# Splitting the hidden-activation rounding between the Scalar and Vector engines, and reordering the start-up work (reach transpose, tile counts, first FFN weight load)

A Trainium2 kernel in raw Bass, reviewed for correctness before it was run.

## The reference

~~~python
import numpy as np
import jax
import jax.numpy as jnp
def _softmax(x, axis=-1):
    return jax.nn.softmax(x, axis=axis)
def _gelu(x):
    return jax.nn.gelu(x, approximate=True)
def _silu(x):
    return jax.nn.silu(x)
def _sigmoid(x):
    return jax.nn.sigmoid(x)
def _layernorm(x, axis=-1, eps=1e-05):
    m = jnp.mean(x, axis=axis, keepdims=True)
    v = jnp.var(x, axis=axis, keepdims=True)
    return (x - m) / jnp.sqrt(v + eps)
def _scatter_add(tgt, idx, src, axis=0):
    return tgt.at[idx].add(src)
def _segment_sum(src, seg, n):
    return jax.ops.segment_sum(src, seg, n)
kernel_name = 'mk_xattn_ffn_d1_seqx_r2_8ded20'
def setup_inputs(seed: int=0):
    np.random.seed(seed)
    _w = jnp.asarray
    def _rec_inputs():
        import jax
        import jax.numpy as jnp
        _rk = jax.random.key(seed)
        x = 7.22e-05 + 1 * jax.random.normal(jax.random.fold_in(_rk, 1), (8, 100, 512), jnp.float32)
        _lenS = 100 - jax.random.randint(jax.random.fold_in(_rk, 7), (8,), 0, max(1, 100 // 4) + 1, jnp.int32)
        _lenS2 = 722 - jax.random.randint(jax.random.fold_in(_rk, 8), (8,), 0, max(1, 722 // 4) + 1, jnp.int32)
        _ctx_1024P = jax.random.normal(jax.random.fold_in(_rk, 11), (8, 16, 512), jnp.float32)
        _ctx_1024c = jax.random.dirichlet(jax.random.fold_in(_rk, 511), 0.3 * jnp.ones((16,), jnp.float32), (8, 722))
        _ctx_1024t = jnp.einsum('bsk,bkd->bsd', _ctx_1024c, _ctx_1024P)
        _ctx_1024t = _ctx_1024t * jax.lax.rsqrt(jnp.mean(jnp.square(_ctx_1024t)) + 1e-12) * 0.953939
        ctx_1024 = -1.39393e-06 + 0.999914 * (_ctx_1024t + 0.3 * jax.random.normal(jax.random.fold_in(_rk, 611), (8, 722, 512), jnp.float32))
        _validS = jnp.arange(100)[None, :] < _lenS[:, None]
        _validS2 = jnp.arange(722)[None, :] < _lenS2[:, None]
        _causal = jnp.tril(jnp.ones((100, 100), dtype=bool))
        mask_BxS2_ik0 = jnp.where(jnp.broadcast_to(_validS2[:, :], (8, 722)), 0, 1).astype(jnp.int32)
        return (x, ctx_1024, mask_BxS2_ik0)
    x, ctx_1024, mask_BxS2_ik0 = _rec_inputs()
    def _L0_xattn_setup():
        import jax, jax.numpy as jnp
        import numpy as np
        EMBED_DIM = 512
        N_HEAD = 16
        HEAD_DIM = EMBED_DIM // N_HEAD
        key = jax.random.key(seed)
        ks = jax.random.split(key, 12)
        B, T, S, C = (8, 512, 256, EMBED_DIM)
        scale = 1.0 / np.sqrt(C)
        x = jax.random.normal(ks[0], (B, T, C), dtype=jnp.float32)
        context = jax.random.normal(ks[1], (B, S, C), dtype=jnp.float32)
        context_mask = jax.random.randint(ks[2], (B, S), 0, 2, dtype=jnp.int32)
        context_mask = context_mask.at[:, 0].set(1)
        Wq = jax.random.normal(ks[3], (C, C), dtype=jnp.float32) * scale
        bq = jnp.zeros((C,), dtype=jnp.float32)
        Wk = jax.random.normal(ks[4], (C, C), dtype=jnp.float32) * scale
        bk = jnp.zeros((C,), dtype=jnp.float32)
        Wv = jax.random.normal(ks[5], (C, C), dtype=jnp.float32) * scale
        bv = jnp.zeros((C,), dtype=jnp.float32)
        Wp = jax.random.normal(ks[6], (C, C), dtype=jnp.float32) * scale
        bp = jnp.zeros((C,), dtype=jnp.float32)
        return {'x': x, 'context': context, 'context_mask': context_mask, 'Wq': Wq, 'bq': bq, 'Wk': Wk, 'bk': bk, 'Wv': Wv, 'bv': bv, 'Wp': Wp, 'bp': bp}
    _L0_xattn_all = _L0_xattn_setup()
    _L0_xattn_in = {k: v for k, v in _L0_xattn_all.items() if k in ('Wq', 'bq', 'Wk', 'bk', 'Wv', 'bv', 'Wp', 'bp')}
    del _L0_xattn_all
    def _L0_ffn_setup():
        import jax, jax.numpy as jnp
        import numpy as np
        HIDDEN = 512
        INNER = 2048
        def _weight_quant(w):
            scale = 1.0 / jnp.clip(jnp.mean(jnp.abs(w)), 1e-05)
            wq = jnp.clip(jnp.round(w * scale), -1.0, 1.0) / scale
            return w + jax.lax.stop_gradient(wq - w)
        def _act_quant(x):
            scale = 127.0 / jnp.clip(jnp.max(jnp.abs(x), axis=-1, keepdims=True), 1e-05)
            xq = jnp.clip(jnp.round(x * scale), -128.0, 127.0) / scale
            return x + jax.lax.stop_gradient(xq - x)
        def _bitlinear(x, w):
            return jnp.einsum('bsi,oi->bso', _act_quant(x), _weight_quant(w))
        key = jax.random.key(seed)
        k0, k1, k2, k3 = jax.random.split(key, 4)
        x = jax.random.normal(k0, (4, 1024, HIDDEN), dtype=jnp.float32)
        w_gate = jax.random.normal(k1, (INNER, HIDDEN), dtype=jnp.float32) / np.sqrt(HIDDEN)
        w_up = jax.random.normal(k2, (INNER, HIDDEN), dtype=jnp.float32) / np.sqrt(HIDDEN)
        w_down = jax.random.normal(k3, (HIDDEN, INNER), dtype=jnp.float32) / np.sqrt(INNER)
        return {'x': x, 'w_gate': w_gate, 'w_up': w_up, 'w_down': w_down}
    _L0_ffn_all = _L0_ffn_setup()
    _L0_ffn_in = {k: v for k, v in _L0_ffn_all.items() if k in ('w_gate', 'w_up', 'w_down')}
    del _L0_ffn_all
    return {'x': x, 'ctx_1024': ctx_1024, 'mask_BxS2_ik0': mask_BxS2_ik0, 'L0_xattn_Wq': _L0_xattn_in['Wq'], 'L0_xattn_bq': _L0_xattn_in['bq'], 'L0_xattn_Wk': _L0_xattn_in['Wk'], 'L0_xattn_bk': _L0_xattn_in['bk'], 'L0_xattn_Wv': _L0_xattn_in['Wv'], 'L0_xattn_bv': _L0_xattn_in['bv'], 'L0_xattn_Wp': _L0_xattn_in['Wp'], 'L0_xattn_bp': _L0_xattn_in['bp'], 'L0_ffn_w_gate': _L0_ffn_in['w_gate'], 'L0_ffn_w_up': _L0_ffn_in['w_up'], 'L0_ffn_w_down': _L0_ffn_in['w_down']}
def reference(x, ctx_1024, mask_BxS2_ik0, L0_xattn_Wq, L0_xattn_bq, L0_xattn_Wk, L0_xattn_bk, L0_xattn_Wv, L0_xattn_bv, L0_xattn_Wp, L0_xattn_bp, L0_ffn_w_gate, L0_ffn_w_up, L0_ffn_w_down):
    import jax
    import jax.numpy as jnp
    def _L0_xattn_ref(x, context, context_mask, Wq, bq, Wk, bk, Wv, bv, Wp, bp):
        import jax, jax.numpy as jnp
        import numpy as np
        EMBED_DIM = 512
        N_HEAD = 16
        HEAD_DIM = EMBED_DIM // N_HEAD
        B, T, C = x.shape
        S = context.shape[1]
        H, D = (N_HEAD, HEAD_DIM)
        q = (jnp.einsum('btc,oc->bto', x, Wq) + bq).reshape(B, T, H, D).transpose(0, 2, 1, 3)
        k = (jnp.einsum('bsc,oc->bso', context, Wk) + bk).reshape(B, S, H, D).transpose(0, 2, 1, 3)
        v = (jnp.einsum('bsc,oc->bso', context, Wv) + bv).reshape(B, S, H, D).transpose(0, 2, 1, 3)
        att = jnp.einsum('bhtd,bhsd->bhts', q, k) * (1.0 / jnp.sqrt(jnp.float32(D)))
        mask = context_mask[:, None, None, :]
        att = jnp.where(mask == 0, -jnp.inf, att)
        att = jax.nn.softmax(att, axis=-1)
        att = jnp.nan_to_num(att, nan=0.0)
        y = jnp.einsum('bhts,bhsd->bhtd', att, v)
        y = y.transpose(0, 2, 1, 3).reshape(B, T, C)
        y = jnp.einsum('btc,oc->bto', y, Wp) + bp
        return y
    def _L0_ffn_ref(x, w_gate, w_up, w_down):
        import jax, jax.numpy as jnp
        import numpy as np
        HIDDEN = 512
        INNER = 2048
        def _weight_quant(w):
            scale = 1.0 / jnp.clip(jnp.mean(jnp.abs(w)), 1e-05)
            wq = jnp.clip(jnp.round(w * scale), -1.0, 1.0) / scale
            return w + jax.lax.stop_gradient(wq - w)
        def _act_quant(x):
            scale = 127.0 / jnp.clip(jnp.max(jnp.abs(x), axis=-1, keepdims=True), 1e-05)
            xq = jnp.clip(jnp.round(x * scale), -128.0, 127.0) / scale
            return x + jax.lax.stop_gradient(xq - x)
        def _bitlinear(x, w):
            return jnp.einsum('bsi,oi->bso', _act_quant(x), _weight_quant(w))
        gate = jax.nn.silu(_bitlinear(x, w_gate))
        up = _bitlinear(x, w_up)
        return _bitlinear(gate * up, w_down)
    x = x + _L0_xattn_ref(_layernorm(x, axis=-1), ctx_1024, mask_BxS2_ik0, L0_xattn_Wq, L0_xattn_bq, L0_xattn_Wk, L0_xattn_bk, L0_xattn_Wv, L0_xattn_bv, L0_xattn_Wp, L0_xattn_bp)
    x = x + _L0_ffn_ref(_layernorm(x, axis=-1), L0_ffn_w_gate, L0_ffn_w_up, L0_ffn_w_down)
    return x
_drawn_inputs = setup_inputs
def setup_inputs(seed=0):
    import zlib
    import numpy as np
    out = dict(_drawn_inputs(seed))
    spreads = {'L0_xattn_bq': (0.0, 0.315),
     'L0_xattn_bk': (0.0, 0.8),
     'L0_xattn_bv': (0.0, 0.1),
     'L0_xattn_bp': (0.0, 0.1)}
    factors = {}
    for name, (base, spread) in spreads.items():
        noise = np.random.default_rng([zlib.crc32(name.encode()), seed]).standard_normal(out[name].shape)
        drawn = base * np.exp(spread * noise) if base else spread * noise
        out[name] = jnp.asarray(drawn.astype(out[name].dtype))
    for name, factor in factors.items():
        out[name] = (out[name] * factor).astype(out[name].dtype)
    return out
~~~

## The kernel before

This version passed the check below.

Parts that the change does not touch are left out, as marked.

~~~python
from contextlib import ExitStack
import numpy as np
import concourse.bass as bass
from concourse import mybir
F32 = mybir.dt.float32
BF16 = mybir.dt.bfloat16
I32 = mybir.dt.int32
ALU = mybir.AluOpType
ACT = mybir.ActivationFunctionType
AX = mybir.AxisListType
P = 128
ROUND = 1.5 * 2.0 ** 23
MASKED = -1e30
LEAST_MAX = -1e20
EPS = 1e-5
def xattn_ffn(nc, x, ctx_t, mask, wq_t, bq, wk_t, bk, wv_t, bv, wp_t, bp, wg_t, wu_t, wd_t, out):
    B, T, C = x.shape
    KT_N = C // P
    S_PAD = ctx_t.shape[2]
    S = S_PAD - P
    D = 32
    H = C // D
    G = H // 4
    INNER = wg_t.shape[1]
    NC = INNER // 512
    IK = INNER // P
    W_ELEMS = KT_N * INNER
    HALF = W_ELEMS // 2
    ABS_PARTS = 8
    ABS_PART = W_ELEMS // ABS_PARTS
    PARTS = 16
    PART = W_ELEMS // PARTS
    MAX_TILES = -(-S // P)
    SOFTMAX_SCALE = 1.0 / float(np.sqrt(np.float32(D)))
    DV = D + 1
    SLOTS = 3
    PAIRS = (B - 2) // 2
    assert B == 2 * PAIRS + 2 and PAIRS == 3
    with ExitStack() as ctx:
        def sb(name, shape, dt=F32):
            return ctx.enter_context(nc.sbuf_tensor(name, shape, dt))
        def sem(name):
            return ctx.enter_context(nc.semaphore(name))
# ... lines 44 to 46 left out
        wp = sb("wp", [P, KT_N, C])
        ffw = [sb(f"ffw{m}", [P, W_ELEMS]) for m in range(3)]
        tern = [w[:, 0:HALF].bitcast(BF16) for w in ffw]
        tern_tmp = sb("tern_tmp", [P, 2, PART], BF16)
        x_all = sb("x_all", [T, B, C])
# ... lines 52 to 79 left out
        mask_add_more = sb("mask_add_more", [1, P], BF16)
        info = sb("info", [1, 3 * B], I32)
        info_f = sb("info_f", [1, 3 * B])
        reach = sb("reach", [B, 2])
        stat = sb("stat", [T, B, 6])
# ... lines 85 to 112 left out
        x_clip = sb("x_clip", [T, 1])
        reach_d = sb("reach_d", [1, B])
        h_rec = sb("h_rec", [T, 1])
        h_scale = sb("h_scale", [T, 1])
        c_down = sb("c_down", [T, B])
        probs_flat = probs[0:B, :, :].rearrange("p h s -> p (h s)")
# ... lines 119 to 123 left out
        pos_down = probs_t_flat[:, S:2 * S]
        hid = probs[:, :, :].rearrange("p h s -> p (h s)")
        wk_flat = wk[:, :, :].rearrange("p k c -> p (k c)")
        hid_int = wk_flat[0:T, 0:INNER // 2].bitcast(BF16)
        hid_q = wk_flat[0:T, INNER // 2:INNER].bitcast(BF16)
        wq_flat = wq[:, :, :].rearrange("p k c -> p (k c)")
        gate_act = wq_flat[0:T, 0:SLOTS * 512].rearrange("p (c n) -> p c n", c=SLOTS)
# ... lines 131 to 133 left out
        ps = ctx.enter_context(nc.psum_tensor("ps", [P, 8, 512], F32))
        J0, J1, Y0 = 4, 5, 6
        BANKS_GATE, BANKS_UP = (4, 0, 2), (5, 1, 3)
        BANK_T, BANK_DOWN = 6, 7
        REACH_BANKS = (6, 7)
# ... lines 139 to 142 left out
        ld_wq, ld_wk, ld_wv, ld_wp = (sem(n) for n in ("ld_wq", "ld_wk", "ld_wv", "ld_wp"))
        ld_ffw = [sem(f"ld_ffw{m}") for m in range(3)]
        ld_ctx, ld_mrow = sem("ld_ctx"), sem("ld_mrow")
        consts, zeros, mask_chain, reach_ready, reach_mm, start_ready, info_ready = (
            sem(n) for n in ("consts", "zeros", "mask_chain", "reach_ready", "reach_mm", "start_ready", "info_ready"))
        ln_chain, veps_ready, rstd_ready = sem("ln_chain"), sem("veps_ready"), sem("rstd_ready")
        xn_ready, xnt_mm, xnt_ready, xbp_ready = (sem(n) for n in ("xn_ready", "xnt_mm", "xnt_ready", "xbp_ready"))
# ... lines 150 to 159 left out
        av_mm, den_ready, rden_ready, y_ready = (sem(n) for n in ("av_mm", "den_ready", "rden_ready", "y_ready"))
        yt_mm, yt_ready, z_mm, x1_ready = (sem(n) for n in ("yt_mm", "yt_ready", "z_mm", "x1_ready"))
        st2_ready, mv2_ready, veps2_ready, rstd2_ready = (
            sem(n) for n in ("st2_ready", "mv2_ready", "veps2_ready", "rstd2_ready"))
        h2_ready, xabs_ready, xclip_ready, xrec_ready, xscale_ready, xround_ready, xint_ready, xq_ready = (
            sem(n) for n in ("h2_ready", "xabs_ready", "xclip_ready", "xrec_ready", "xscale_ready",
                             "xround_ready", "xint_ready", "xq_ready"))
        abs_ready, asum_ready, aall_ready, wmean_ready, wclip_ready, wscale_ready = (
            sem(n) for n in ("abs_ready", "asum_ready", "aall_ready", "wmean_ready", "wclip_ready", "wscale_ready"))
        wround_ready, tern_ready, tint_ready = sem("wround_ready"), sem("tern_ready"), sem("tint_ready")
        ld_more1, ld_mmore1, madd1, k1_mm, k1_ready, s1_mm, max1 = (
            sem(n) for n in ("ld_more1", "ld_mmore1", "madd1", "k1_mm", "k1_ready", "s1_mm", "max1"))
        ld_more2, ld_mmore2, madd2, k2_mm, k2_ready, v2_mm, v2_ready, s2_mm, sub2_first, sub2, exp2, pt2_mm, av2 = (
            sem(n) for n in ("ld_more2", "ld_mmore2", "madd2", "k2_mm", "k2_ready", "v2_mm", "v2_ready", "s2_mm",
                             "sub2_first", "sub2", "exp2", "pt2_mm", "av2"))
        xqt_mm, xqt_ready, gate_mm, up_mm, silu_ready, hid_ready = (
            sem(n) for n in ("xqt_mm", "xqt_ready", "gate_mm", "up_mm", "silu_ready", "hid_ready"))
        cg_ready, habs4_ready, habs_ready, hclip_ready, hrec_ready, hscale_ready, hround_ready, hint_ready, hq_ready = (
            sem(n) for n in ("cg_ready", "habs4_ready", "habs_ready", "hclip_ready", "hrec_ready", "hscale_ready",
                             "hround_ready", "hint_ready", "hq_ready"))
        ht_mm, ht_ready, down_mm, out_ready, stored = (
            sem(n) for n in ("ht_mm", "ht_ready", "down_mm", "out_ready", "stored"))
        block = ctx.enter_context(nc.Block())
        def load_more(eng, i):
            return eng.value_load(info[0:1, bass.ds(B + i, 1)], min_val=0, max_val=MAX_TILES - 1)
        def load_before(eng, i):
            return eng.value_load(info[0:1, bass.ds(2 * B + i, 1)], min_val=0, max_val=(MAX_TILES - 1) * B)
        @block.sync
        def _(sp):
            sp.dma_start(m_int, mask[:, 0:S]).then_inc(ld_mask, 16)
            sp.dma_start(x_all[:, 0, :], x[0]).then_inc(ld_x0, 16)
            sp.dma_start(wq[:, :, :], wq_t.rearrange("(k p) o -> p k o", p=P)).then_inc(ld_wq, 16)
            sp.dma_start(wk[:, :, :], wk_t.rearrange("(k p) o -> p k o", p=P)).then_inc(ld_wk, 16)
            def tile_start(i, tile):
                first = sp.value_load(info[0:1, bass.ds(i, 1)], min_val=0, max_val=S)
                return first if isinstance(tile, int) else nc.s_assert_within(
                    first + P * tile, 0, S,
                    skip_runtime_bounds_check_because="a further tile starts before the last unmasked position")
            def load_tile(i, at, dst, row, done, row_done):
                src = ctx_t[bass.ds(i, 1), :, bass.ds(at, P)].rearrange("b (k p) s -> p (b k) s", p=P)
                sp.dma_start(dst, src).then_inc(done, 16)
                sp.dma_start(row, mask[bass.ds(i, 1), bass.ds(at, P)]).then_inc(row_done, 16)
            sp.wait_ge(start_ready, 1)
            load_tile(0, tile_start(0, 0), ctx_tile[:, :, :], mask_row[:, :], ld_ctx, ld_mrow)
            sp.dma_start(bq_c[:, :], bq).then_inc(ld_bias, 16)
            sp.dma_start(bk_c[:, :], bk).then_inc(ld_bias, 16)
            sp.dma_start(x_all[:, 1, :], x[1]).then_inc(ld_x1, 16)
            sp.dma_start(bv_b[:, :], bv.partition_broadcast(P)).then_inc(ld_bias, 16)
            sp.dma_start(bp_b[:, :], bp.partition_broadcast(T)).then_inc(ld_bias, 16)
            sp.dma_start(wv[:, :, :], wv_t.rearrange("(k p) o -> p k o", p=P)).then_inc(ld_wv, 16)
            sp.dma_start(x_all[:, 2:B, :], x[2:B].rearrange("b t c -> t b c")).then_inc(ld_x, 16)
            sp.dma_start(wp[:, :, :], wp_t.rearrange("(k p) o -> p k o", p=P)).then_inc(ld_wp, 16)
            sp.dma_start(ffw[0][:, :].rearrange("p (k n) -> p k n", k=KT_N),
                         wg_t.rearrange("(k p) n -> p k n", p=P)).then_inc(ld_ffw[0], 16)
            def step(i, last=False):
                more = load_more(sp, i)
                with sp.If(more > 0):
                    before = load_before(sp, i)
                    with sp.Fori(0, more) as j:
                        at = tile_start(i, j + 1)
                        sp.wait_ge(more_used, before * 2 + (j + 1))
                        load_tile(i, at, ctx_more[:, :, :], mask_row_more, ld_more1, ld_mmore1)
                if not last:
                    at = tile_start(i + 1, 0)
                    sp.wait_ge(v_mm, i + 1)
                    sp.wait_ge(madd_ready, i + 1)
                    load_tile(i + 1, at, ctx_tile[:, :, :], mask_row[:, :], ld_ctx, ld_mrow)
                with sp.If(more > 0):
                    before = load_before(sp, i)
                    with sp.Fori(0, more) as j:
                        at = tile_start(i, j + 1)
                        sp.wait_ge(more_used, before * 2 + more + (j + 1))
                        load_tile(i, at, ctx_more[:, :, :], mask_row_more, ld_more2, ld_mmore2)
            sp.wait_ge(info_ready, 1)
            step(0)
            step(1)
            sp.dma_start(ffw[1][:, :].rearrange("p (k n) -> p k n", k=KT_N),
                         wu_t.rearrange("(k p) n -> p k n", p=P)).then_inc(ld_ffw[1], 16)
            step(2)
            sp.dma_start(ffw[2][:, :].rearrange("p (k n) -> p k n", k=IK),
                         wd_t.rearrange("(k p) n -> p k n", p=P)).then_inc(ld_ffw[2], 16)
            with sp.Fori(3, B - 1) as i:
                step(i)
            step(B - 1, last=True)
            with sp.Fori(0, B) as b:
                sp.wait_ge(out_ready, b + 1)
                sp.dma_start(out[bass.ds(b, 1), :, :].rearrange("b t c -> t (b c)"),
                             x_all[:, bass.ds(b, 1), :].rearrange("t b c -> t (b c)")).then_inc(stored, 16)
            sp.wait_ge(stored, 16 * B)
        @block.gpsimd
        def _(pool):
            pool.iota(pos_down, pattern=[[-1, S]], base=S, channel_multiplier=0).then_inc(consts, 1)
            pool.iota(pos_up, pattern=[[1, S]], base=1, channel_multiplier=0).then_inc(consts, 1)
# ... lines 253 to 266 left out
            pool.wait_ge(xn_ready, 1)
            pool.tensor_tensor(x_all[:, 0, :], x_all[:, 0, :], bp_b[:, :], ALU.add).then_inc(xbp_ready, 1)
            pool.wait_ge(veps_ready, 3)
            pool.tensor_tensor(rstd[:, 2:B], veps[:, 2:B], minus_half[0:T, 2:B], ALU.pow).then_inc(rstd_ready, 1)
            def add_bias(i):
                pool.wait_ge(xn_ready, i + 1)
                row = x_all[:, bass.ds(i, 1), :].rearrange("t b c -> t (b c)")
                pool.tensor_tensor(row, row, bp_b[:, :], ALU.add).then_inc(xbp_ready, 1)
            def inverse_deviation(i):
                pool.wait_ge(veps2_ready, i + 1)
                pool.tensor_tensor(rstd2[:, :], veps2[:, :], minus_half[0:T, 0:1], ALU.pow).then_inc(rstd2_ready, 1)
            def weight_scale(m):
                pool.wait_ge(asum_ready, m + 1)
                pool.partition_all_reduce(abs_all[:, m:m + 1], abs_sum[:, m:m + 1], P,
                                          bass.bass_isa.ReduceOp.add).then_inc(aall_ready, 1)
                pool.wait_ge(aall_ready, m + 1)
                pool.tensor_scalar(w_mean[:, m:m + 1], abs_all[:, m:m + 1], 1.0 / (P * W_ELEMS), 1e-5,
                                   ALU.mult, ALU.max).then_inc(wmean_ready, 1)
                pool.wait_ge(wmean_ready, m + 1)
                pool.tensor_tensor(w_scale[:, m:m + 1], w_mean[:, m:m + 1], minus_one[:, :], ALU.pow)\
                    .then_inc(wscale_ready, 1)
            def weight_round(m):
                pool.wait_ge(wscale_ready, m + 1)
                for half in range(2):
                    part = ffw[m][:, half * HALF:(half + 1) * HALF]
                    pool.tensor_scalar(part, part, w_scale[:, m:m + 1], ROUND, ALU.mult, ALU.add)\
                        .then_inc(wround_ready, 1)
            add_bias(1)
# ... lines 295 to 304 left out
        def _(pe):
            def warm_up(products):
                zero = q_bd[:, :, :, :].rearrange("p g q t -> p (g q t)").bitcast(BF16)
                for _ in range(products):
                    pe.matmul(ps[:, J0, :], zero[:, 0:P], zero[:, P:P + 512], start=True, stop=True)
            def reach_transpose(k):
                pe.wait_ge(reach_ready, k + 1)
                pe.transpose(ps[0:1, REACH_BANKS[k], 0:B], reach[:, k:k + 1], ident[0:B, 0:B]).then_inc(reach_mm, 1)
            def transposes(bank, src, mm):
                dst = ps[:, bank, 0:KT_N * T].rearrange("p (k t) -> p k t", k=KT_N)
# ... lines 315 to 423 left out
            def project_out(bank):
                for k in range(KT_N):
                    last = pe.matmul(ps[0:T, bank, :], y_t[:, k, :], wp[:, k, :], start=(k == 0), stop=(k == KT_N - 1))
                last.then_inc(z_mm, 1)
            def xq_transposes(b, bank):
                dst = ps[:, bank, 0:KT_N * T // 2].bitcast(BF16).rearrange("p (k t) -> p k t", k=KT_N)
                for k in range(KT_N):
                    last = pe.transpose(dst[:, k, :], xq_all[:, bass.ds(b, 1), k * P:(k + 1) * P]
                                        .rearrange("t b c -> t (b c)"), ident_b[0:T, 0:T])
                last.then_inc(xqt_mm, 1)
            pe.wait_ge(zeros, 1)
            warm_up(6)
            pe.wait_ge(consts, 9)
            reach_transpose(0)
            warm_up(4)
            pe.wait_ge(xn_ready, 1)
            transposes(J1, xn, xnt_mm)
            reach_transpose(1)
            pe.wait_ge(ld_wq, 16)
            pe.wait_ge(xnt_ready, 1)
            project_q(q_mm)
            pe.wait_ge(ld_wk, 16)
            pe.wait_ge(ld_ctx, 16)
            project_k(ctx_tile, k_mm)
            pe.wait_ge(ld_wv, 16)
            pe.wait_ge(q_ready, 1)
            project_v(ctx_tile, v_mm)
            pe.wait_ge(info_ready, 1)
            front(0, first=True)
            with pe.Fori(1, B - 1) as i:
                more = load_more(pe, i - 1)
                back(i - 1, more)
                front(i)
            back(B - 2, load_more(pe, B - 2))
            more = front(B - 1, last=True)
            back(B - 1, more, last=True)
            w_gate = tern[0].rearrange("p (k n) -> p k n", k=KT_N)
            w_up = tern[1].rearrange("p (k n) -> p k n", k=KT_N)
            w_down = tern[2].rearrange("p (k n) -> p k n", k=IK)
# ... lines 463 to 479 left out
            def step2(b, last=False):
                pe.wait_ge(xqt_ready, b + 1)
                pe.wait_ge(hid_ready, b * NC)
                for c in range(SLOTS):
                    gate_up(c)
                pe.wait_ge(hq_ready, b * 2 - 1)
                hid_transposes(0)
                pe.wait_ge(hid_ready, b * NC + 1)
                gate_up(3)
                pe.wait_ge(hq_ready, b * 2)
                pe.wait_ge(ht_ready, b * 2 - 1)
                hid_transposes(1)
# ... lines 492 to 518 left out
            step2(B - 1, last=True)
            pe.wait_ge(hq_ready, B * 2 - 1)
            hid_transposes(0)
            pe.wait_ge(hq_ready, B * 2)
            pe.wait_ge(ht_ready, B * 2 - 1)
            hid_transposes(1)
# ... lines 525 to 529 left out
        def _(act):
            def evacuate_t(bank, dst, mm, count, done):
                act.wait_ge(mm, count)
                act.activation(dst[:, :, :], ps[:, bank, 0:KT_N * T].rearrange("p (k t) -> p k t", k=KT_N),
                               ACT.Copy).then_inc(done, 1)
            def weight_abs(m):
                act.wait_ge(ld_ffw[m], 16)
                act.wait_ge(q_mm, 2 * m + 2)
                for part in range(ABS_PARTS):
                    if part:
                        act.wait_ge(abs_ready, ABS_PARTS * m + part)
                    act.activation(abs_scratch, ffw[m][:, part * ABS_PART:(part + 1) * ABS_PART],
                                   ACT.Abs, accum_out=abs_part[:, m, part:part + 1]).then_inc(abs_ready, 1)
                act.wait_ge(abs_ready, ABS_PARTS * (m + 1))
            def step(i, first=False, last=False):
                more = load_more(act, i)
                if not last:
                    evacuate_t(J1, xn_t, xnt_mm, i + 2, xnt_ready)
                if not first:
                    evacuate_t(J0, y_t, yt_mm, i, yt_ready)
                for half in range(2):
                    act.wait_ge(sub_ready[half], i + 1)
                    part = probs[:, 8 * half:8 * half + 8, :]
                    act.activation(part, part, ACT.Exp, scale=SOFTMAX_SCALE).then_inc(exp_ready[half], 1)
                if last:
                    evacuate_xq(0, J1)
                for half in range(2):
                    act.wait_ge(pt_mm[half], i + 1)
                    src = ps[:, 2 * half:2 * half + 2, 0:4 * T].rearrange("p b (h t) -> p b h t", t=T)
                    dst = probs_t[:, 8 * half:8 * half + 8, :].rearrange("p (b h) t -> p b h t", b=2)
                    act.activation(dst, src, ACT.Copy).then_inc(pt_ready[half], 1)
                with act.If(more > 0):
                    before = load_before(act, i)
                    with act.Fori(0, more) as j:
                        act.wait_ge(sub2, before + j + 1)
                        act.activation(probs[:, :, :], probs[:, :, :], ACT.Exp, scale=SOFTMAX_SCALE).then_inc(exp2, 1)
            def evacuate_xq(b, bank):
                act.wait_ge(xqt_mm, b + 1)
                act.activation(xq_t, ps[:, bank, 0:KT_N * T // 2].bitcast(BF16)
                               .rearrange("p (k t) -> p k t", k=KT_N), ACT.Copy).then_inc(xqt_ready, 1)
            def silu(b, c):
                act.wait_ge(gate_mm, b * NC + (c + 1))
                act.activation(gate_act[:, c % SLOTS, :], ps[0:T, BANKS_GATE[c % SLOTS], :], ACT.Silu,
                               scale=c_gate[:, 0:1]).then_inc(silu_ready, 1)
            def evacuate_hid(b, half):
                act.wait_ge(ht_mm, b * 2 + (half + 1))
                act.activation(hid_t[:, 8 * half:8 * half + 8, :], ps[:, BANK_T, 0:8 * T // 2].bitcast(BF16)
                               .rearrange("p (k t) -> p k t", k=8), ACT.Copy).then_inc(ht_ready, 1)
            def step2(b, last=False):
                act.wait_ge(cg_ready, b + 1)
                for c in range(SLOTS):
                    silu(b, c)
                evacuate_hid(b - 1, 0)
                silu(b, 3)
                evacuate_hid(b - 1, 1)
                if not last:
                    evacuate_xq(b + 1, BANK_T)
            evacuate_t(J1, xn_t, xnt_mm, 1, xnt_ready)
            act.wait_ge(info_ready, 1)
            for m in range(3):
                step(2 * m, first=(m == 0))
                weight_abs(m)
                step(2 * m + 1)
            step(B - 2)
            step(B - 1, last=True)
            act.wait_ge(cg_ready, 1)
            silu(0, 0)
            evacuate_t(BANK_T, y_t, yt_mm, B, yt_ready)
            for c in range(1, NC):
                silu(0, c)
            evacuate_xq(1, BANK_T)
            with act.Fori(1, B - 1) as b:
                step2(b)
            step2(B - 1, last=True)
            evacuate_hid(B - 1, 0)
            evacuate_hid(B - 1, 1)
        @block.vector
        def _(dve):
            dve.memset(q_bd[:, :, :, :], 0.0).then_inc(zeros, 1)
            dve.memset(v_aug[:, :, D:DV], 1.0)
            dve.memset(v_aug_more[:, :, D:DV], 1.0).then_inc(more_used, 1)
            chain = [0]
            def link(ins):
                chain[0] += 1
                ins.then_inc(mask_chain, 1)
                dve.wait_ge(mask_chain, chain[0])
            def find_reach(k, pos):
                link(dve.tensor_tensor(m_count, m_valid, pos, ALU.mult))
                dve.tensor_reduce(reach[:, k:k + 1], m_count, AX.X, ALU.max).then_inc(reach_ready, 1)
            def stats(b):
# ... lines 620 to 622 left out
            def variances(first, end):
                dve.wait_ge(ln_chain, 2 * end)
                dve.tensor_scalar(veps[:, first:end], mv[:, first:end, 1], EPS, None, ALU.add).then_inc(veps_ready, 1)
            def normalise(b):
                row = x_all[:, bass.ds(b, 1), :].rearrange("t b c -> t (b c)")
                dve.tensor_scalar(xn[:, :], row, mv[:, bass.ds(b, 1), 0:1].rearrange("t b k -> t (b k)"),
                                  rstd[:, bass.ds(b, 1)], ALU.subtract, ALU.mult).then_inc(xn_ready, 1)
            dve.wait_ge(ld_mask, 16)
            link(dve.tensor_scalar(m_valid, m_int, 0.0, None, ALU.not_equal))
            dve.wait_ge(consts, 2)
            find_reach(0, pos_down)
            dve.wait_ge(ld_x0, 16)
            stats(0)
            variances(0, 1)
            reach_down, reach_up = (ps[0:1, bank, 0:B] for bank in REACH_BANKS)
            start_f, more_f, before_f = (info_f[0:1, k * B:(k + 1) * B] for k in range(3))
            dve.wait_ge(reach_mm, 1)
            link(dve.tensor_scalar(start_f, reach_down, -1.0, float(S), ALU.mult, ALU.add))
            dve.tensor_copy(info[0:1, 0:B], start_f).then_inc(start_ready, 1)
            dve.wait_ge(rstd_ready, 1)
            normalise(0)
            dve.wait_ge(reach_ready, 1)
            find_reach(1, pos_up)
            dve.wait_ge(reach_mm, 2)
            link(dve.tensor_tensor(reach_d[:, :], reach_up, start_f, ALU.subtract))
            link(dve.tensor_scalar(more_f, reach_d[:, :], float(P), 0.0, ALU.is_gt, ALU.add))
            for t in range(2, MAX_TILES):
                link(dve.scalar_tensor_tensor(more_f, reach_d[:, :], float(t * P), more_f, ALU.is_gt, ALU.add))
            link(dve.memset(before_f, 0.0))
            for b in range(1, B):
                link(dve.scalar_tensor_tensor(before_f[:, b:b + 1], more_f[:, b - 1:b], 0.0, before_f[:, b - 1:b],
                                              ALU.add, ALU.add))
            dve.tensor_copy(info[0:1, B:3 * B], info_f[0:1, B:3 * B]).then_inc(info_ready, 1)
            dve.wait_ge(ld_x1, 16)
            stats(1)
            variances(1, 2)
            dve.wait_ge(rstd_ready, 2)
            dve.wait_ge(xnt_mm, 1)
            normalise(1)
            def mask_addend(dst, row, done):
                return dve.tensor_scalar(dst[:, :], row, 0.0, MASKED, ALU.is_equal, ALU.mult).then_inc(done, 1)
            def block_q():
                for q in range(4):
                    rows = slice(q * D, (q + 1) * D)
                    last = dve.tensor_tensor(q_bd[rows, :, q, :],
                                             ps[rows, J1, 0:G * T].rearrange("p (g t) -> p g t", t=T),
                                             bq_c[rows, :].unsqueeze(2).to_broadcast([D, G, T]), ALU.add)
                last.then_inc(q_ready, 1)
            def add_k_bias(dst, done):
                dve.tensor_tensor(dst[:, :, :], ps[:, J0, :].rearrange("p (g s) -> p g s", s=P),
                                  bk_c[:, :].unsqueeze(2).to_broadcast([P, G, P]), ALU.add).then_inc(done, 1)
            def add_v_bias(dst, done):
                dve.tensor_tensor(dst[:, :, 0:D], ps[:, J1, :].rearrange("p (h d) -> p h d", d=D),
                                  bv_b[:, :].rearrange("p (h d) -> p h d", d=D), ALU.add).then_inc(done, 1)
            def subtract_max(half, done):
                heads = slice(8 * half, 8 * half + 8)
                dve.tensor_tensor(probs[:, heads, :], score_banks[:, heads, :],
                                  row_max[:, heads].unsqueeze(2).to_broadcast([T, 8, P]), ALU.subtract)\
                    .then_inc(done, 1)
            dve.wait_ge(ld_bias, 64)
            dve.wait_ge(q_mm, 1)
            block_q()
            dve.wait_ge(ld_mrow, 16)
            mask_addend(mask_add, mask_row[:, :], madd_ready)
            dve.wait_ge(k_mm, 1)
            add_k_bias(k_t, k_ready)
            dve.wait_ge(v_mm, 1)
            add_v_bias(v_aug, v_ready)
            def residual_and_stats(b, bank=J0):
                dve.wait_ge(z_mm, b + 1)
                dve.wait_ge(xbp_ready, b + 1)
                row = x_all[:, bass.ds(b, 1), :].rearrange("t b c -> t (b c)")
                dve.tensor_tensor(row, ps[0:T, bank, :], row, ALU.add).then_inc(x1_ready, 1)
                dve.wait_ge(x1_ready, b + 1)
                dve.bn_stats(stat2[:, :], row).then_inc(st2_ready, 1)
                dve.wait_ge(st2_ready, b + 1)
                dve.bn_aggr(mv2[:, :], stat2[:, :]).then_inc(mv2_ready, 1)
                dve.wait_ge(mv2_ready, b + 1)
                dve.tensor_scalar(veps2[:, :], mv2[:, 1:2], EPS, None, ALU.add).then_inc(veps2_ready, 1)
            def quantise_x(b):
                row = x_all[:, bass.ds(b, 1), :].rearrange("t b c -> t (b c)")
                dve.wait_ge(rstd2_ready, b + 1)
                dve.tensor_scalar(h2[:, :], row, mv2[:, 0:1], rstd2[:, 0:1], ALU.subtract, ALU.mult)\
                    .then_inc(h2_ready, 1)
                dve.wait_ge(h2_ready, b + 1)
# ... lines 708 to 712 left out
                dve.reciprocal(xrec[:, :], x_clip[:, :]).then_inc(xrec_ready, 1)
                dve.tensor_scalar(dq[:, bass.ds(b, 1)], x_clip[:, :], 1.0 / 127.0, None, ALU.mult)
                dve.wait_ge(xrec_ready, b + 1)
                dve.tensor_scalar(xscale[:, :], xrec[:, :], 127.0, None, ALU.mult).then_inc(xscale_ready, 1)
                dve.wait_ge(xscale_ready, b + 1)
                dve.tensor_scalar(h2[:, :], h2[:, :], xscale[:, 0:1], ROUND, ALU.mult, ALU.add)\
                    .then_inc(xround_ready, 1)
                dve.wait_ge(xround_ready, b + 1)
                dve.tensor_scalar(h2_int, h2[:, :], ROUND, 127.0, ALU.subtract, ALU.min)\
                    .then_inc(xint_ready, 1)
                dve.wait_ge(xint_ready, b + 1)
                dve.tensor_scalar(xq_all[:, bass.ds(b, 1), :].rearrange("t b c -> t (b c)"), h2_int, -128.0,
                                  None, ALU.max).then_inc(xq_ready, 1)
            def weight_sum(m):
                dve.wait_ge(abs_ready, ABS_PARTS * (m + 1))
                dve.tensor_reduce(abs_sum[:, m:m + 1], abs_part[:, m, :], AX.X, ALU.add).then_inc(asum_ready, 1)
            def ternary(m, parts):
                for part in range(parts[0], parts[-1] + 2):
                    if part in parts:
                        dve.wait_ge(wround_ready, 2 * m + 2 * part // PARTS + 1)
                        if part > 1 or m:
                            dve.wait_ge(tern_ready, PARTS * m + part - 1)
                        dve.tensor_scalar(tern_tmp[:, part % 2, :], ffw[m][:, part * PART:(part + 1) * PART],
                                          ROUND, 1.0, ALU.subtract, ALU.min).then_inc(tint_ready, 1)
                    if part > parts[0]:
                        dve.wait_ge(tint_ready, PARTS * m + part)
# ... lines 739 to 741 left out
            def step(i, first=False, last=False, matrix=None, matrix_rest=None):
                more = load_more(dve, i)
                dve.memset(max_more[:, :], LEAST_MAX).then_inc(run_init, 1)
                with dve.If(more > 0):
# ... lines 746 to 748 left out
                    with dve.Fori(0, more) as j:
# ... lines 750 to 757 left out
                        dve.tensor_tensor(max_more[:, :], max_more[:, :], tile_max[:, :], ALU.max).then_inc(more_used, 1)
                        dve.wait_ge(info_ready, 1)
                        dve.wait_ge(more_used, before * 2 + (j + 2))
                for half in range(2):
# ... lines 762 to 830 left out
                dve.tensor_tensor(y[:, :].rearrange("p (b h d) -> p b h d", b=2, d=D), y_banks[:, :, :, 0:D],
                                  rden[:, :].rearrange("p (b h) -> p b h", b=2).unsqueeze(3)
                                  .to_broadcast([T, 2, 8, D]), ALU.mult).then_inc(y_ready, 1)
            step(0, first=True)
            for m in range(3):
# ... lines 836 to 838 left out
            def scales(b):
                dve.tensor_tensor(c_gate[:, :], dq[:, bass.ds(b, 1)], w_mean[0:T, 0:1], ALU.mult)
                dve.tensor_tensor(c_up[:, :], dq[:, bass.ds(b, 1)], w_mean[0:T, 1:2], ALU.mult).then_inc(cg_ready, 1)
            def product(b, c):
                dve.wait_ge(up_mm, b * NC + (c + 1))
                dve.wait_ge(silu_ready, b * NC + (c + 1))
                dve.scalar_tensor_tensor(hid[:, c * 512:(c + 1) * 512], ps[0:T, BANKS_UP[c % SLOTS], :], c_up[:, 0:1],
                                         gate_act[:, c % SLOTS, :], ALU.mult, ALU.mult).then_inc(hid_ready, 1)
            def largest(b, c):
                dve.wait_ge(hid_ready, b * NC + (c + 1))
                dve.tensor_reduce(h_abs4[:, c:c + 1], hid[:, c * 512:(c + 1) * 512], AX.X, ALU.max,
                                  apply_absolute_value=True).then_inc(habs4_ready, 1)
            def largest_of_all(b):
                dve.wait_ge(habs4_ready, b * NC + NC)
                dve.tensor_reduce(h_abs[:, :], h_abs4[:, :], AX.X, ALU.max).then_inc(habs_ready, 1)
            def quantise_hidden(b, first=False):
                dve.wait_ge(habs_ready, b + 1)
                dve.tensor_scalar(h_clip[:, :], h_abs[:, :], 1e-5, None, ALU.max).then_inc(hclip_ready, 1)
                dve.wait_ge(hclip_ready, b + 1)
                dve.reciprocal(h_rec[:, :], h_clip[:, :]).then_inc(hrec_ready, 1)
                dve.tensor_scalar(c_down[:, bass.ds(b, 1)], h_clip[:, :], 1.0 / 127.0, w_mean[0:T, 2:3],
                                  ALU.mult, ALU.mult)
                dve.wait_ge(hrec_ready, b + 1)
                dve.tensor_scalar(h_scale[:, :], h_rec[:, :], 127.0, None, ALU.mult).then_inc(hscale_ready, 1)
                dve.wait_ge(hscale_ready, b + 1)
                def scale_and_round(cols, half):
                    dve.tensor_scalar(hid[:, cols], hid[:, cols], h_scale[:, 0:1], ROUND, ALU.mult, ALU.add)\
                        .then_inc(hround_ready, 1)
                def clip_above(cols, half):
                    dve.wait_ge(hround_ready, b * 2 + (half + 1))
                    dve.tensor_scalar(hid_int[:, cols], hid[:, cols], ROUND, 127.0, ALU.subtract, ALU.min)\
                        .then_inc(hint_ready, 1)
                def clip_below(cols, half):
                    dve.wait_ge(hint_ready, b * 2 + (half + 1))
                    if not first:
                        dve.wait_ge(ht_mm, b * 2 + (half - 1))
                    dve.tensor_scalar(hid_q[:, cols], hid_int[:, cols], -128.0, None, ALU.max).then_inc(hq_ready, 1)
                left, right = (slice(0, INNER // 2), 0), (slice(INNER // 2, INNER), 1)
                scale_and_round(*left)
                clip_above(*left)
                scale_and_round(*right)
                clip_below(*left)
                clip_above(*right)
                clip_below(*right)
            def output(b):
                dve.wait_ge(down_mm, b + 1)
                row = x_all[:, bass.ds(b, 1), :].rearrange("t b c -> t (b c)")
                dve.scalar_tensor_tensor(row, ps[0:T, BANK_DOWN, :], c_down[:, bass.ds(b, 1)], row,
                                         ALU.mult, ALU.add).then_inc(out_ready, 1)
            def step2(b, first=False, last=False):
                for c in range(NC):
                    product(b, c)
                    if c:
                        largest(b, c - 1)
                    if first and c == 1:
                        residual_and_stats(B - 1, BANK_DOWN)
                largest(b, NC - 1)
                largest_of_all(b)
                if not last:
                    scales(b + 1)
                quantise_hidden(b, first)
# ... lines 900 to 909 left out
def kernel(x, ctx_1024, mask_BxS2_ik0, L0_xattn_Wq, L0_xattn_bq, L0_xattn_Wk, L0_xattn_bk, L0_xattn_Wv, L0_xattn_bv,
# ... lines 911 to 918 left out
    B, S, C = context.shape
# ... lines 920 to 923 left out
    arrays = {
# ... lines 925 to 928 left out
        "wp_t": by_rows(L0_xattn_Wp), "bp": np.ascontiguousarray(L0_xattn_bp),
        "wg_t": by_rows(L0_ffn_w_gate), "wu_t": by_rows(L0_ffn_w_up), "wd_t": by_rows(L0_ffn_w_down),
    }
    nc = bacc.Bacc("TRN2", target_bir_lowering=False, num_devices=1)
    args = {n: nc.dram_tensor(f"in_{n}", a.shape, mybir.dt.from_np(a.dtype), kind="ExternalInput").ap()
            for n, a in arrays.items()}
    out = nc.dram_tensor("out", arrays["x"].shape, F32, kind="ExternalOutput").ap()
# ... lines 936 to 939 left out
~~~

## The change

The change shortens two critical paths. In the FFN, the Scalar engine scales and rounds the right half of the hidden row with one `ACT.Copy` carrying scale and bias, while the Vector engine handles the left half; `hround_left` and `hround_right` replace `hround_ready`. At start-up, the second reach transpose moves behind `project_q`, and the computation of further-tile counts moves behind `block_q`, so that the first query projection starts sooner. The gate weight load is issued after `step(0)`, so it no longer competes with the loads needed first.

~~~diff
--- before.py
+++ after.py
@@ -173,11 +173,11 @@
             sem(n) for n in ("ld_more2", "ld_mmore2", "madd2", "k2_mm", "k2_ready", "v2_mm", "v2_ready", "s2_mm",
                              "sub2_first", "sub2", "exp2", "pt2_mm", "av2"))
         xqt_mm, xqt_ready, gate_mm, up_mm, silu_ready, hid_ready = (
             sem(n) for n in ("xqt_mm", "xqt_ready", "gate_mm", "up_mm", "silu_ready", "hid_ready"))
-        cg_ready, habs4_ready, habs_ready, hclip_ready, hrec_ready, hscale_ready, hround_ready, hint_ready, hq_ready = (
+        cg_ready, habs4_ready, habs_ready, hclip_ready, hrec_ready, hscale_ready, hround_left, hround_right, hint_ready, hq_ready = (
             sem(n) for n in ("cg_ready", "habs4_ready", "habs_ready", "hclip_ready", "hrec_ready", "hscale_ready",
-                             "hround_ready", "hint_ready", "hq_ready"))
+                             "hround_left", "hround_right", "hint_ready", "hq_ready"))
         ht_mm, ht_ready, down_mm, out_ready, stored = (
             sem(n) for n in ("ht_mm", "ht_ready", "down_mm", "out_ready", "stored"))
         block = ctx.enter_context(nc.Block())
         def load_more(eng, i):
@@ -208,10 +208,8 @@
             sp.dma_start(bp_b[:, :], bp.partition_broadcast(T)).then_inc(ld_bias, 16)
             sp.dma_start(wv[:, :, :], wv_t.rearrange("(k p) o -> p k o", p=P)).then_inc(ld_wv, 16)
             sp.dma_start(x_all[:, 2:B, :], x[2:B].rearrange("b t c -> t b c")).then_inc(ld_x, 16)
             sp.dma_start(wp[:, :, :], wp_t.rearrange("(k p) o -> p k o", p=P)).then_inc(ld_wp, 16)
-            sp.dma_start(ffw[0][:, :].rearrange("p (k n) -> p k n", k=KT_N),
-                         wg_t.rearrange("(k p) n -> p k n", p=P)).then_inc(ld_ffw[0], 16)
             def step(i, last=False):
                 more = load_more(sp, i)
                 with sp.If(more > 0):
                     before = load_before(sp, i)
@@ -231,8 +229,10 @@
                         sp.wait_ge(more_used, before * 2 + more + (j + 1))
                         load_tile(i, at, ctx_more[:, :, :], mask_row_more, ld_more2, ld_mmore2)
             sp.wait_ge(info_ready, 1)
             step(0)
+            sp.dma_start(ffw[0][:, :].rearrange("p (k n) -> p k n", k=KT_N),
+                         wg_t.rearrange("(k p) n -> p k n", p=P)).then_inc(ld_ffw[0], 16)
             step(1)
             sp.dma_start(ffw[1][:, :].rearrange("p (k n) -> p k n", k=KT_N),
                          wu_t.rearrange("(k p) n -> p k n", p=P)).then_inc(ld_ffw[1], 16)
             step(2)
@@ -437,12 +437,12 @@
             reach_transpose(0)
             warm_up(4)
             pe.wait_ge(xn_ready, 1)
             transposes(J1, xn, xnt_mm)
-            reach_transpose(1)
             pe.wait_ge(ld_wq, 16)
             pe.wait_ge(xnt_ready, 1)
             project_q(q_mm)
+            reach_transpose(1)
             pe.wait_ge(ld_wk, 16)
             pe.wait_ge(ld_ctx, 16)
             project_k(ctx_tile, k_mm)
             pe.wait_ge(ld_wv, 16)
@@ -574,8 +574,12 @@
             def evacuate_hid(b, half):
                 act.wait_ge(ht_mm, b * 2 + (half + 1))
                 act.activation(hid_t[:, 8 * half:8 * half + 8, :], ps[:, BANK_T, 0:8 * T // 2].bitcast(BF16)
                                .rearrange("p (k t) -> p k t", k=8), ACT.Copy).then_inc(ht_ready, 1)
+            def scale_and_round(b):
+                act.wait_ge(hscale_ready, b + 1)
+                right = hid[:, INNER // 2:INNER]
+                act.activation(right, right, ACT.Copy, bias=ROUND, scale=h_scale[:, 0:1]).then_inc(hround_right, 1)
             def step2(b, last=False):
                 act.wait_ge(cg_ready, b + 1)
                 for c in range(SLOTS):
                     silu(b, c)
@@ -583,8 +587,9 @@
                 silu(b, 3)
                 evacuate_hid(b - 1, 1)
                 if not last:
                     evacuate_xq(b + 1, BANK_T)
+                scale_and_round(b)
             evacuate_t(J1, xn_t, xnt_mm, 1, xnt_ready)
             act.wait_ge(info_ready, 1)
             for m in range(3):
                 step(2 * m, first=(m == 0))
@@ -597,8 +602,9 @@
             evacuate_t(BANK_T, y_t, yt_mm, B, yt_ready)
             for c in range(1, NC):
                 silu(0, c)
             evacuate_xq(1, BANK_T)
+            scale_and_round(0)
             with act.Fori(1, B - 1) as b:
                 step2(b)
             step2(B - 1, last=True)
             evacuate_hid(B - 1, 0)
@@ -642,18 +648,8 @@
             dve.wait_ge(rstd_ready, 1)
             normalise(0)
             dve.wait_ge(reach_ready, 1)
             find_reach(1, pos_up)
-            dve.wait_ge(reach_mm, 2)
-            link(dve.tensor_tensor(reach_d[:, :], reach_up, start_f, ALU.subtract))
-            link(dve.tensor_scalar(more_f, reach_d[:, :], float(P), 0.0, ALU.is_gt, ALU.add))
-            for t in range(2, MAX_TILES):
-                link(dve.scalar_tensor_tensor(more_f, reach_d[:, :], float(t * P), more_f, ALU.is_gt, ALU.add))
-            link(dve.memset(before_f, 0.0))
-            for b in range(1, B):
-                link(dve.scalar_tensor_tensor(before_f[:, b:b + 1], more_f[:, b - 1:b], 0.0, before_f[:, b - 1:b],
-                                              ALU.add, ALU.add))
-            dve.tensor_copy(info[0:1, B:3 * B], info_f[0:1, B:3 * B]).then_inc(info_ready, 1)
             dve.wait_ge(ld_x1, 16)
             stats(1)
             variances(1, 2)
             dve.wait_ge(rstd_ready, 2)
@@ -681,8 +677,18 @@
                     .then_inc(done, 1)
             dve.wait_ge(ld_bias, 64)
             dve.wait_ge(q_mm, 1)
             block_q()
+            dve.wait_ge(reach_mm, 2)
+            link(dve.tensor_tensor(reach_d[:, :], reach_up, start_f, ALU.subtract))
+            link(dve.tensor_scalar(more_f, reach_d[:, :], float(P), 0.0, ALU.is_gt, ALU.add))
+            for t in range(2, MAX_TILES):
+                link(dve.scalar_tensor_tensor(more_f, reach_d[:, :], float(t * P), more_f, ALU.is_gt, ALU.add))
+            link(dve.memset(before_f, 0.0))
+            for b in range(1, B):
+                link(dve.scalar_tensor_tensor(before_f[:, b:b + 1], more_f[:, b - 1:b], 0.0, before_f[:, b - 1:b],
+                                              ALU.add, ALU.add))
+            dve.tensor_copy(info[0:1, B:3 * B], info_f[0:1, B:3 * B]).then_inc(info_ready, 1)
             dve.wait_ge(ld_mrow, 16)
             mask_addend(mask_add, mask_row[:, :], madd_ready)
             dve.wait_ge(k_mm, 1)
             add_k_bias(k_t, k_ready)
@@ -860,27 +866,19 @@
                                   ALU.mult, ALU.mult)
                 dve.wait_ge(hrec_ready, b + 1)
                 dve.tensor_scalar(h_scale[:, :], h_rec[:, :], 127.0, None, ALU.mult).then_inc(hscale_ready, 1)
                 dve.wait_ge(hscale_ready, b + 1)
-                def scale_and_round(cols, half):
-                    dve.tensor_scalar(hid[:, cols], hid[:, cols], h_scale[:, 0:1], ROUND, ALU.mult, ALU.add)\
-                        .then_inc(hround_ready, 1)
-                def clip_above(cols, half):
-                    dve.wait_ge(hround_ready, b * 2 + (half + 1))
+                left, right = slice(0, INNER // 2), slice(INNER // 2, INNER)
+                dve.tensor_scalar(hid[:, left], hid[:, left], h_scale[:, 0:1], ROUND, ALU.mult, ALU.add)\
+                    .then_inc(hround_left, 1)
+                for half, cols, rounded in ((0, left, hround_left), (1, right, hround_right)):
+                    dve.wait_ge(rounded, b + 1)
                     dve.tensor_scalar(hid_int[:, cols], hid[:, cols], ROUND, 127.0, ALU.subtract, ALU.min)\
                         .then_inc(hint_ready, 1)
-                def clip_below(cols, half):
                     dve.wait_ge(hint_ready, b * 2 + (half + 1))
                     if not first:
                         dve.wait_ge(ht_mm, b * 2 + (half - 1))
                     dve.tensor_scalar(hid_q[:, cols], hid_int[:, cols], -128.0, None, ALU.max).then_inc(hq_ready, 1)
-                left, right = (slice(0, INNER // 2), 0), (slice(INNER // 2, INNER), 1)
-                scale_and_round(*left)
-                clip_above(*left)
-                scale_and_round(*right)
-                clip_below(*left)
-                clip_above(*right)
-                clip_below(*right)
             def output(b):
                 dve.wait_ge(down_mm, b + 1)
                 row = x_all[:, bass.ds(b, 1), :].rearrange("t b c -> t (b c)")
                 dve.scalar_tensor_tensor(row, ps[0:T, BANK_DOWN, :], c_down[:, bass.ds(b, 1)], row,
~~~

## The check

The check is the build for the chip, then a run in the instruction-level simulator with its race detector on. The run must end, and the outputs must be finite and agree with the reference within bounds. The ways it can end:

A. it passes
B. a data race: two accesses to the same memory (SBUF, PSUM or DRAM) that nothing orders, a PSUM bank conflict among them
C. a semaphore race: a wait that different increments can meet, or an increment or clear that is not ordered with a wait and can change what the wait sees
D. deadlock or hang: instructions wait on each other for ever, whether the build finds the cycle, the simulator stops, or the run times out
E. NaN or inf turns up in an output or on the way
F. wrong values: finite, but they differ from the reference by more than the check allows
G. a read of memory that was never written or still holds another tile's data, or an access out of bounds
H. the build refuses the kernel: no space, an operand or instruction that the hardware rules do not allow, or a check of the builder such as low-precision accumulation
I. the chip stops the program with an error

## The review, before the run

**Start-up: the `info` table (least trust).** DVE writes the tile counts with `dve.tensor_copy(info[0:1, B:3 * B], ...).then_inc(info_ready, 1)`. SP, ACT and PE each run `wait_ge(info_ready, 1)` before their first `load_more`. DVE does not: `step(0, first=True)` opens with `more = load_more(dve, i)`, a register load of `info[0:1, B]`.

Before the change, later waits covered this by position. After the copy came `stats(1)`, then `variances(1, 2)` with `wait_ge(ln_chain, 4)`, then `wait_ge(rstd_ready, 2)`. Both depend on DVE instructions issued after the copy, so in-order completion put the copy behind them.

Now the copy sits after `block_q()`. The DVE waits left between it and `load_more(dve, 0)` are these:
- `wait_ge(ld_mrow, 16)`: an SP DMA released by `start_ready`, which is earlier than the copy.
- `wait_ge(k_mm, 1)`: PE after `ld_wk`, `ld_ctx` and `reach_transpose(1)`, none of which follows the copy.
- `wait_ge(v_mm, 1)`: PE after `ld_wv` and `q_ready` 1, and `q_ready` is signalled by `block_q`, before the copy.

The last `link` covers `before_f`, not the copy. DVE never waits on `madd_ready`, `k_ready` or `v_ready` here. The `wait_ge(info_ready, 1)` inside the further-tile loop comes after the register load.

So a DVE write and a DVE register read of the same bytes have no semaphore between them. The Trainium skill's "VectorE: DVE Perf Modes" says that the drain does not make a same-engine read-after-write safe. "Advanced Engine Details and Errata" says that the sequencer pushes engine instructions into a queue and runs control instructions itself. Elsewhere the kernel guards such cases, as with `link` and the `reach_ready` wait before `m_count` is reused. In time the copy probably lands first, so the value would be right, but a detector that follows ordering should report it.

**Start-up: the rest.**
- `mask_chain` links keep their relative order, so the counts hold.
- `reach_transpose(1)` writes bank 7 and DVE reads it after `reach_mm` 2. PE reaches `front(0)` only after `info_ready`, so bank 7 is not reused early.
- No cycle is visible: `info_ready` now needs `q_mm` 1 and `ld_bias` 64. SP issues the bias and `wq` loads before its own `info_ready` wait, and ACT evacuates `xn_t` before its wait.

**`ffw[0]` load.** Its first visible consumer is `weight_abs(0)`, behind `ld_ffw[0]` and after ACT `step(0)`. SP `step(0)` needs `v_mm`, `madd_ready` and `more_used`, none of which needs the gate weights. Safe.

**Right half of `hid`.** `product(b, 2)` and `product(b, 3)` write it and `largest` reads it. Both precede the `hscale_ready` increment that ACT awaits with `b + 1`. DVE waits for `hround_right` at `b + 1` before it reads the rounded right half, which also protects `h_scale` and the next batch's products. The left columns are disjoint.

**Counts.** `hround_left` and `hround_right` each gain one per batch, and their waits are `b + 1`. `hint_ready` and `hq_ready` still gain two. The `ht_mm` waits, `2b - 1` and `2b`, are unchanged.

**FFN deadlock.** ACT reaches `scale_and_round(b)` after `evacuate_hid(b - 1, 1)` and `evacuate_xq(b + 1)`. Those depend on `hq_ready` of batch `b - 1`, not of `b`. In the last trip it precedes `evacuate_hid(B - 1, 0)`. No cycle found; part of the PE schedule is not shown.

**Numerics and legality.** Copy with an immediate bias and a `[T, 1]` scale computes `scale * in + bias` in FP32. A single rounding could differ from DVE's two only at ties. `silu` already uses a pointer scale. A refusal or a dropped bias is a small risk.

Chances: A 0.34, B 0.54, C 0.02, D 0.03, E 0.01, F 0.02, G 0.01, H 0.02, I 0.01.

Forecast: B

## The result

The version failed with a data race.

~~~text
RaceCondition: Single-core race (core 0)
READ(info) without proper synchronization with prior op WRITE(info) which is DVE instruction #37, but this READ is only synchronized with DVE instructions through #36.
Prior Instruction I-2717 : DVE TensorCopy wait:S[mask_chain]>=18 out=[dt.int32@info_set+8:[[24, 1], [1, 16]]] in=[dt.float32@info_f_set+8:[[24, 1], [1, 16]]]  update:S[info_ready]++1
Current Instruction I-2725 : DVE TensorLoad out=[R[DVE_tmp_load_info_2724]] in=[dt.int32@info_set+8:[[24, 1], [1, 1]]] 
~~~

## The repair

A later version passed the same check. Against the failing version:

~~~diff
--- before.py
+++ after.py
@@ -168,19 +168,20 @@
             sem(n) for n in ("abs_ready", "asum_ready", "aall_ready", "wmean_ready", "wclip_ready", "wscale_ready"))
         wround_ready, tern_ready, tint_ready = sem("wround_ready"), sem("tern_ready"), sem("tint_ready")
         ld_more1, ld_mmore1, madd1, k1_mm, k1_ready, s1_mm, max1 = (
             sem(n) for n in ("ld_more1", "ld_mmore1", "madd1", "k1_mm", "k1_ready", "s1_mm", "max1"))
         ld_more2, ld_mmore2, madd2, k2_mm, k2_ready, v2_mm, v2_ready, s2_mm, sub2_first, sub2, exp2, pt2_mm, av2 = (
             sem(n) for n in ("ld_more2", "ld_mmore2", "madd2", "k2_mm", "k2_ready", "v2_mm", "v2_ready", "s2_mm",
                              "sub2_first", "sub2", "exp2", "pt2_mm", "av2"))
         xqt_mm, xqt_ready, gate_mm, up_mm, silu_ready, hid_ready = (
             sem(n) for n in ("xqt_mm", "xqt_ready", "gate_mm", "up_mm", "silu_ready", "hid_ready"))
-        cg_ready, habs4_ready, habs_ready, hclip_ready, hrec_ready, hscale_ready, hround_left, hround_right, hint_ready, hq_ready = (
+        (cg_ready, habs4_ready, habs_ready, hclip_ready, hrec_ready, hscale_ready, hround_left, hround_right,
+         hint_ready, hq_ready) = (
             sem(n) for n in ("cg_ready", "habs4_ready", "habs_ready", "hclip_ready", "hrec_ready", "hscale_ready",
                              "hround_left", "hround_right", "hint_ready", "hq_ready"))
         ht_mm, ht_ready, down_mm, out_ready, stored = (
             sem(n) for n in ("ht_mm", "ht_ready", "down_mm", "out_ready", "stored"))
         block = ctx.enter_context(nc.Block())
         def load_more(eng, i):
             return eng.value_load(info[0:1, bass.ds(B + i, 1)], min_val=0, max_val=MAX_TILES - 1)
         def load_before(eng, i):
             return eng.value_load(info[0:1, bass.ds(2 * B + i, 1)], min_val=0, max_val=(MAX_TILES - 1) * B)
@@ -686,18 +687,19 @@
             link(dve.memset(before_f, 0.0))
             for b in range(1, B):
                 link(dve.scalar_tensor_tensor(before_f[:, b:b + 1], more_f[:, b - 1:b], 0.0, before_f[:, b - 1:b],
                                               ALU.add, ALU.add))
             dve.tensor_copy(info[0:1, B:3 * B], info_f[0:1, B:3 * B]).then_inc(info_ready, 1)
             dve.wait_ge(ld_mrow, 16)
             mask_addend(mask_add, mask_row[:, :], madd_ready)
             dve.wait_ge(k_mm, 1)
             add_k_bias(k_t, k_ready)
+            dve.wait_ge(info_ready, 1)
             dve.wait_ge(v_mm, 1)
             add_v_bias(v_aug, v_ready)
             def residual_and_stats(b, bank=J0):
                 dve.wait_ge(z_mm, b + 1)
                 dve.wait_ge(xbp_ready, b + 1)
                 row = x_all[:, bass.ds(b, 1), :].rearrange("t b c -> t (b c)")
                 dve.tensor_tensor(row, ps[0:T, bank, :], row, ALU.add).then_inc(x1_ready, 1)
                 dve.wait_ge(x1_ready, b + 1)
                 dve.bn_stats(stat2[:, :], row).then_inc(st2_ready, 1)
~~~

## Which parts matter

Each of these was run through the same check:

- only the part of the repair at lines 177 to 177 (from `cg_ready, habs4_ready, habs_ready, hclip_ready, hrec_ready, hscale_rea`) of the failing version: failed with a data race, as before
- only the part of the repair at lines 695 to 695 (from `dve.wait_ge(v_mm, 1)`) of the failing version: passed the check

## Why

The fault is on one engine. DVE writes the tile counts with `dve.tensor_copy(info[0:1, B:3 * B], info_f[0:1, B:3 * B]).then_inc(info_ready, 1)`. DVE later reads the first count itself with `more = load_more(dve, i)`, the opening line of `step(0, first=True)`. No DVE wait between the two depends on the copy.

The tool text matches this. The write starts at element 8 of `info` and covers 16 elements, which with B = 8 is `info[0:1, B:3 * B]`. The read is one element at 8, which is `B + i` with i = 0.

The copy's printed wait, `S[mask_chain]>=18`, can be counted. Before the moved block come four links: `m_valid`, `find_reach(0, pos_down)`, `start_f` and `find_reach(1, pos_up)`. The block adds `reach_d`, the first `more_f`, four more for t = 2 to 5 (MAX_TILES is 6 for S = 722), the `before_f` memset and seven for b = 1 to 7. The total is 18. The last link immediately precedes the copy, so DVE is known to have finished the instruction before the copy and no more. That fits "only synchronized with DVE instructions through #36" with the copy as #37.

Three waits follow the copy before the load, and none extends that point:
- `ld_mrow` comes from an SP load released by `start_ready`, which is signalled earlier.
- `k_mm` comes from PE after `reach_transpose(1)`, `ld_wk` and `ld_ctx`.
- `v_mm` comes from `project_v`, which needs `ld_wv` and `q_ready`. `block_q` signals `q_ready` before the copy. PE's own `pe.wait_ge(info_ready, 1)` stands after `project_v`, so `v_mm` does not carry `info_ready`.

The increments of `mask_addend`, `add_k_bias` and `add_v_bias` are not awaited by DVE in this stretch. The existing `dve.wait_ge(info_ready, 1)` inside the further-tile loop comes after the load, and only under `dve.If(more > 0)`.

Before the change, `stats(1)` and `variances(1, 2)` followed the copy. The latter waits for `ln_chain` 4, and then DVE waited for `rstd_ready` 2. Both need DVE instructions issued after the copy, so the copy was covered by position. Moving the block behind `block_q()` removed that cover.

The repair's added line, `dve.wait_ge(info_ready, 1)` before `dve.wait_ge(v_mm, 1)`, decides the matter: it passed alone. It is a real cure. The only visible increment of `info_ready` belongs to the copy, so the wait passes only once the copy is complete, and the load follows it in DVE's program order. The wrapped tuple of semaphore names at line 177 changes layout only; applied alone, it failed with the race as before.

Because the added wait alone passes, the rest of the change is cleared by this check: the rounding on ACT, the split rounding semaphores, the later `ffw[0]` load and the moved reach transpose. The runs do not show what value the unguarded load would have returned. Putting the wait directly before `step(0, first=True)` should also order the pair (not run).

## On a chip

Harm is possible but not shown: the printed `TensorLoad` carries no wait, so if it runs ahead of the queued copy, DVE takes an unwritten or stale tile count and may branch differently from PE, ACT and SP, which could give wrong results or a hang. This rests on the code and on the Trainium skill's "VectorE: DVE Perf Modes", which says that the drain after a DVE op does not make a same-engine read after a write safe; its measurements are of tensor and scalar operands, not of a register load, and there one intervening DVE op removed the stale read, while three stand between the copy and the load here. No run on a chip is shown.

## The review in hindsight

The review named the fault, the two instructions and the letter. The deciding step was to ask, for each wait between the copy and `load_more(dve, 0)`, whether it depended on anything issued after the copy, and to see that "The last `link` covers `before_f`, not the copy." It also found why the earlier version passed: `wait_ge(ln_chain, 4)` and `wait_ge(rstd_ready, 2)` had covered the copy only by position.

One remark was not supported: "In time the copy probably lands first, so the value would be right". No timing was worked out. Four engine instructions lie from the copy to the load: the copy, `mask_addend`, `add_k_bias` and `add_v_bias`. The skill gives VectorE a queue of depth 8, so a sequencer that runs ahead is not excluded. The forecast did not rest on that remark.

The other areas it called safe, the ACT rounding and the `ffw[0]` load, are confirmed by the run with only the added wait. Its 0.34 for a pass was generous once every wait had been ruled out.

## What to carry to other kernels

When a block of instructions moves within one engine's stream, list the reads that relied on waits standing after its old place, and check that a wait which depends on the block's last write still stands between that write and each read. Count register loads by the writing engine as readers: the other engines here waited for `info_ready`, while the producer did not. For each wait in between, ask whether its increment depends on an instruction issued at or after the write; a later wait that does not leaves that write and read unordered.
